# A change to a kernel

A Trainium2 kernel in raw Bass. Each change is traced through the code before it is run; then its result is given, and at the end why.

## The inputs

The reference program's inputs, by name, type and shape:

~~~text
x: float32 [4, 256, 256]
fside_BxSxS_0: float32 [4, 256, 256]
cond_512: float32 [4, 64]
L0_cond_w: float32 [256]
L0_cond_u: float32 [256]
L0_attn_W: float32 [256, 256]
L0_attn_g1: float32 [16]
L0_attn_g2: float32 [16]
L0_attn_g3: float32 [16]
L0_cond2_w: float32 [256]
L0_cond2_u: float32 [256]
L0_ffn_weight: bfloat16 [256, 256]
L0_ffn_bias: bfloat16 [256]
L1_cond_w: float32 [256]
L1_cond_u: float32 [256]
L1_attn_w_q: float32 [256, 256]
L1_attn_w_k: float32 [256, 256]
L1_attn_w_v: float32 [256, 256]
L1_attn_w_o: float32 [256, 256]
L1_cond2_w: float32 [256]
L1_cond2_u: float32 [256]
L1_ffn_w1: float32 [1024, 256]
L1_ffn_w2: float32 [256, 1024]
~~~

## The kernel

This version passes the check below. Parts that the changes do not touch are left out, as marked.

~~~python
from contextlib import ExitStack
import numpy as np
import concourse.bass as bass
from concourse import mybir
ALU = mybir.AluOpType
ACT = mybir.ActivationFunctionType
AX = mybir.AxisListType.X
F32 = mybir.dt.float32
BF16 = mybir.dt.bfloat16
F16 = mybir.dt.float16
UP = 1024.0
FP8 = mybir.dt.float8e4
P = 128
B, T, C = 4, 256, 256
HALF = C // P
TT = T // P
SEG = HALF * T
N = B * SEG
H, D = 16, 16
SLOT = 32
CH = 4
PAIRS = H // 2
# ... lines 23 to 33 left out
STEPS = [
# ... lines 35 to 43 left out
    "qkproj_done", "vproj_done", "v_ones", "rope_done", "qkp_done", "v1_done", "qtr_done", "qTb_done", "ktr_done",
    "kT1_done", "kTb_done", "mx_mm_done", "negmax_done", "qre_done", "qT1_done", "s1_done", "e1_done",
# ... lines 46 to 50 left out
def build(nc, xT_d, kT_d, vec_d, cond_d, gains_d, gcol_d, attn0_d, attn0p_d, ffn0_d, bias0_d, attn1_d, w1_d, w2_d,
          ident_d, rope_d, out_d):
    ctx = ExitStack()
    with ctx:
        def sb(name, shape, dt=F32):
            return ctx.enter_context(nc.sbuf_tensor(name, shape, dt))
        S = {n: ctx.enter_context(nc.semaphore(n)) for n in LOADS + STEPS}
# ... lines 58 to 96 left out
        kpf = sb("kp", [P, 2 * 2 * TT * H * SLOT])
        kp = kpf[:].rearrange("p (n r s) -> p n r s", n=2, s=SLOT)
        WIDE = 3 * D
        kv = kpf[:, 0:2 * TT * H * WIDE].rearrange("p (n r s) -> p n r s", n=2, s=WIDE)
        TP = [sb(f"TP{i}", [P, CH, T]) for i in range(4)]
# ... lines 102 to 117 left out
        def f16(i, half):
            return TP[i][:].rearrange("p c t -> p (c t)").bitcast(F16)[:, half * CH * T:(half + 1) * CH * T] \
                .rearrange("p (c t) -> p c t", c=CH)
# ... lines 121 to 125 left out
        bfv = E[:, 4:6].rearrange("p n i c -> p (n i c)").bitcast(BF16).rearrange("p (n c t) -> p n c t", n=4, c=CH)
        qTb = [bfv[:, 0], bfv[:, 1]]
        kTb = [bfv[:, 2], bfv[:, 3]]
        rot1 = [G[1][:, i * SEG:(i + 1) * SEG].rearrange("p (h d) -> p h d", d=D) for i in range(2)]
        rot2 = [G[1][:, (2 + i) * SEG:(3 + i) * SEG].rearrange("p (h d) -> p h d", d=D) for i in range(2)]
        w1a = G[0][:, :].rearrange("p (h n c) -> p h n c", h=HALF, n=4)
        otile = ek[:, 0:2 * C].rearrange("p (i c) -> p i c", i=2)
        xq8 = E[:, 0, 0, :].bitcast(FP8)
        y8 = E[:, 1, :, :].rearrange("p r c -> p (r c)").bitcast(BF16).rearrange("p (b c) -> p b c", b=B)
        w1f = G[3][:, :]
        w2f = wide[:, 0:HALF * HID]
        w1q = wq[:, 0]
        w2q = wq[:, 1]
        wjunk = E[:, 4].rearrange("p i c -> p (i c)").bitcast(BF16)
        x3tok = [G[2][:, i * SEG:(i + 1) * SEG].rearrange("p (u c) -> p u c", u=TT) for i in range(B)]
        xrnd = [ekv[:, i * SEG:(i + 1) * SEG].rearrange("p (u c) -> p u c", u=TT) for i in range(2)]
        xqb = [mid[:, 0, i, 0:SEG // 2].bitcast(BF16).rearrange("p (u c) -> p u c", u=TT) for i in range(2)]
        xqT = [bwd[:, 0, i // 2, (i % 2) * SEG // 2:(i % 2 + 1) * SEG // 2].bitcast(BF16)
               .rearrange("p (u k t) -> p u k t", u=TT, k=HALF) for i in range(B)]
        hrelu = [fwd[:, 1 + i].rearrange("p n c -> p (n c)") for i in range(2)]
        hsq = [ek[:, SEG:3 * SEG], mid[:, 1].rearrange("p n c -> p (n c)")]
        hqb = [kT[:, i * HID // 2:(i + 1) * HID // 2].bitcast(BF16) for i in range(2)]
        hqT = [kT[:, HID + i * HID // 2:HID + (i + 1) * HID // 2].bitcast(BF16) for i in range(2)]
        PS = ctx.enter_context(nc.psum_tensor("PS", [P, 4, 512], F32))
        PM = ctx.enter_context(nc.psum_tensor("PM", [P, 2, 512], F32))
        PO = ctx.enter_context(nc.psum_tensor("PO", [P, 2, 512], F32))
        def seg(b, lo=0, n=SEG):
            return slice(b * SEG + lo, b * SEG + lo + n)
        def wkv_at(n):
            return n // B, n % B, n % RING
        RAMP = 2
        BEFORE = 3 * B - 1
        FILL = (2, 2, 1, 2, 1, 2, 2, 1)
        PART_AT = {}
        for at in range(B * PAIRS):
            for _ in range(FILL[at % PAIRS]):
# ... lines 162 to 168 stand in the diff
            return [key for key, at in PART_AT.items() if at == p]
        def steps0(p, part, lag):
            return [n for n in range(RAMP, BEFORE) if PART_AT[n, part] + lag == p]
        def steps1(p, i, lag=0):
            return [n for n, at in LATE.items() if at[i] + lag == p]
        def prep(p, lag):
            return [b for b, at in PREP.items() if at + lag == p]
        def added(n):
            return 16 * len([m for m in range(1, n + 1) if m % 2 == n % 2])
# ... lines 178 to 194 stand in the diff
        def hid_bank(t):
            return 0 if t >= TILES - 2 and t % 2 else 2
        def tiles(table, p):
            return [t for t, at in enumerate(table) if at == p]
        def again_at(p):
            q, odd = divmod(p + 2, 2)
            return [] if odd or not 0 <= q < B * CH else [divmod(q, CH)]
        def turny_at(p):
            return tiles(TURNY_AT, p)
        def downs(p):
            return len([t for t in range(4) if DOWN_AT[t] < p])
        PO1, DOWN_USES = {}, {}
        for p in SLOTS1:
            for b in turny_at(p):
                PO1["rows", b] = len(PO1)
            for key in again_at(p):
                PO1[("again",) + key] = len(PO1)
            for t in tiles(TURN_AT, p):
                PO1["hidden", t] = len(PO1)
            for b in tiles(X_AT, p):
                PO1["x", b] = len(PO1)
            for t in tiles(DOWN_AT, p):
                DOWN_USES[t] = len(PO1)
        block = ctx.enter_context(nc.Block())
        @block.sync
        def _(sp):
            sp.dma_start(cond[:], cond_d.partition_broadcast(P)).then_inc(S["ld_cond"], 16)
            sp.dma_start(kT[:, seg(0)], kT_d[:, seg(0)]).then_inc(S["ld_k0"], 16)
            sp.dma_start(vec[:], vec_d).then_inc(S["ld_vec"], 16)
            for b in range(2):
                sp.dma_start(xT[:, seg(b)], xT_d[:, seg(b)]).then_inc(S[f"ld_x{b}"], 16)
            sp.dma_start(gcol[:], gcol_d).then_inc(S["ld_gcol"], 16)
# ... lines 227 to 248 left out
        def _(pool):
# ... lines 250 to 263 left out
                nc.gpsimd.dma_start(fwd[:, r], bwd[:, o], accum_op=ALU.add).then_inc(S[f"back_added{o}"], 16)
            nc.gpsimd.memset(lnmin[:], 2.0 ** -60).then_inc(S["ln_bias"], 1)
            nc.gpsimd.memset(epsc[:], EPS_RMS).then_inc(S["pads_set"], 1)
            for i in range(2):
                nc.gpsimd.memset(DT[i][:, 0:SEG + 1:T], 0.0).then_inc(S["decay_edge"], 1)
            nc.gpsimd.memset(bwd[:, :, :, SEG - 1:SEG], 0.0).then_inc(S["decay_edge"], 1)
            pool.wait_ge(S["cond_tanh"], 1)
            nc.gpsimd.tensor_scalar(fb[:], cth[:], 0.05, 0.45, ALU.mult, ALU.add).then_inc(S["decay_ready"], 1)
            link(nc.gpsimd.tensor_scalar(dtf[:], cth[:], 0.25, 0.75, ALU.mult, ALU.add))
            pool.wait_ge(S["decay_exp"], 2)
            for l in range(LAYERS):
                nc.gpsimd.tensor_tensor(dec[:, l], dw[:, l, None, :].broadcast_to([P, B, HALF]),
                                        dtf[:, :, None].broadcast_to([P, B, HALF]),
                                        ALU.mult).then_inc(S["decay_ready"], 1)
            nc.gpsimd.memset(kv[:, :, :, 2 * D:WIDE], 1.0).then_inc(S["pads_set"], 1)
            nc.gpsimd.memset(ones[:], 1.0).then_inc(S["pads_set"], 1)
            nc.gpsimd.memset(vr[:, 0, :, D:2 * D], 0.0).then_inc(S["pads_set"], 1)
            nc.gpsimd.memset(vr[:, 1, :, 0:D], 0.0).then_inc(S["pads_set"], 1)
            add_mid(1)
            add_back(1)
            for n in range(RAMP, BEFORE):
                add_mid(n)
                add_back(n)
            pool.wait_ge(S["kp_clear"], 1)
            half = slice(0, P // 2), slice(P // 2, P)
            kq, kk = slice(0, TT * H), slice(TT * H, 2 * TT * H)
            link(nc.gpsimd.memset(kp[:, :, kk, D:D + 1], 1.0))
            for u in range(TT):
                at = D + 1 + u
                link(nc.gpsimd.memset(kp[half[1], :, TT * H + u * H:TT * H + (u + 1) * H, at:at + 1], BLOCKED))
                link(nc.gpsimd.memset(kp[half[0], :, u * H:(u + 1) * H, at:at + 1], 1.0))
            pool.wait_ge(S["wq_done"], 2)
            nc.gpsimd.memset(vt[:, :, :, D:2 * D], 1.0).then_inc(S["v_ones"], 1)
# ... lines 297 to 307 stand in the diff
                        for n, rows in enumerate((kq, kk)):
                            dst = kp[:, b % 2, rows, :][:, u * H:(u + 1) * H, 0:D]
                            nc.gpsimd.tensor_tensor(dst, rot1[u][:, n * H:(n + 1) * H, :],
                                                    rot2[u][:, n * H:(n + 1) * H, :],
                                                    ALU.add).then_inc(S["qkp_done"], 1)
                for n in steps1(p, 1):
                    add_mid(n)
                for n in steps1(p, 2):
                    add_back(n)
        @block.scalar
        def _(act):
            nc.scalar.preload_act_table_set("exp_and_others")
            def tanh(s, b):
                if s == 0:
                    act.wait_ge(S[f"ld_x{b}"], 16)
                else:
                    act.wait_ge(S["x_done"], B * (s - 1) + b + 1)
                if s == 1:
                    act.wait_ge(S["proj0_done"], b + 1)
                if s == 2:
                    act.wait_ge(S["xq8_done"], b + 1)
                if s == 3:
                    act.wait_ge(S["vproj_done"], b + 1)
                nc.scalar.activation(sg[:, seg(b)], xT[:, seg(b)], ACT.Tanh, scale=0.5).then_inc(S["tanh_done"], 1)
            def prepare(n):
                l, b, r = wkv_at(n)
                if n == 2:
                    act.wait_ge(S["num_early"], 1)
                elif n > 2:
                    act.wait_ge(S[f"mid_added{n % 2}"], added(n - 2))
                for h in range(HALF):
                    nc.scalar.activation(mid[:, n % 2, 0, h * T:(h + 1) * T], kT[:, seg(b, h * T, T)], ACT.Exp,
                                         bias=vec[:, 1, l, h:h + 1]).then_inc(S["prep_done"], 1)
# ... lines 341 to 347 left out
            def wkv(n):
                l, b, r = wkv_at(n)
                if n == 0:
                    act.wait_ge(S["den_early"], 1)
                else:
                    act.wait_ge(S[f"back_added{n % 2}"], added(n))
                nc.scalar.activation(fwd[:, r, 0], fwd[:, r, 0], ACT.Ln, bias=lnmin[:]).then_inc(S["ln_done"], 1)
                act.wait_ge(S["ln_done"], n + 1)
                nc.scalar.activation(fwd[:, r, 0], fwd[:, r, 0], ACT.Exp, scale=-1.0).then_inc(S["rec_done"], 1)
            for b in range(B):
# ... lines 358 to 370 left out
                if b == 1:
                    nc.scalar.preload_act_table_set("natural_log_exp_and_others")
                    act.wait_ge(S["ln_bias"], 1)
                    wkv(0)
# ... lines 375 to 397 left out
            def kT_copy(b, k):
                act.wait_ge(S["ktr0_done"], HALF * b + k + 1)
                if b >= 2:
                    act.wait_ge(S["qk0_done"], PAIRS * (b - 2) + 4 * k + 4)
# ... lines 402 to 429 left out
            for p in range(SLOTS0):
                b, j = divmod(p, PAIRS)
                if p < B * PAIRS:
# ... lines 433 to 437 left out
                if p == 1:
                    weight_abs(1)
                    wkv(1)
                if j == 2 and 1 <= b <= B:
                    yT_copy(b - 1, "ytr0_done", "out0_done", "yT0_done", gv[:])
                if p % 2 == 0 and 0 <= p // 2 - 1 < B * CH:
# ... lines 444 to 454 left out
                for n in steps0(p, 4, 3):
                    wkv(n)
# ... lines 457 to 460 left out
                if p == 28:
                    prepare(BEFORE)
# ... lines 463 to 466 left out
            act.wait_ge(S["vcols_done"], B * CH)
            act.wait_ge(S["decay_edge"], 3)
            nc.scalar.activation(kp[:, :, :, D:SLOT].rearrange("p n r s -> p (n r) s"),
# ... lines 470 to 503 left out
            def again_copy(b, c):
                act.wait_ge(S["qre_done"], CH * b + c + 1)
                if b >= 2:
                    act.wait_ge(S["s1_done"], 2 * PAIRS * (b - 1))
                nc.scalar.activation(qT1[b % 2][:, c, :], PO[:, 1, 0:T], ACT.Copy).then_inc(S["po1_free"], 1)
            def v1_copy(b):
                act.wait_ge(S["vproj_done"], b + 1)
                act.wait_ge(S["wq_done"], 2)
                if b >= 3:
                    act.wait_ge(S["pv1_done"], CH * (b - 2))
                nc.scalar.activation(vt[:, b % 3, :, 0:D], (PS[:, 3, :], PM[:, 0, :])[b > 0].rearrange("p (h d) -> p h d", d=D),
                                     ACT.Copy).then_inc(S["v1_done"], 1)
            def qTb_copy(b):
                act.wait_ge(S["qtr_done"], b + 1)
                if b >= 2:
                    act.wait_ge(S["mx_mm_done"], PAIRS * (b - 1))
                nc.scalar.activation(qTb[b % 2], PM[:].rearrange("p k (c t) -> p (k c) t", t=T),
                                     ACT.Copy).then_inc(S["qTb_done"], 1)
            def kT1_copy(b):
                act.wait_ge(S["ktr_done"], b + 1)
                if b >= 3:
                    act.wait_ge(S["s1_done"], 2 * PAIRS * (b - 2))
                if b >= 2:
                    act.wait_ge(S["mx_mm_done"], PAIRS * (b - 1))
                rows = (PS[:, 0:2], PM[:])[b > 0]
                if b >= 1:
                    nc.scalar.activation(kTb[b % 2], rows.rearrange("p k (c t) -> p (k c) t", t=T),
                                         ACT.Copy).then_inc(S["kTb_done"], 1)
                else:
                    act.wait_ge(S["kTb_done"], 1)
                nc.scalar.activation(kT1[b % 3][:], rows.rearrange("p k (c t) -> p (k c) t", t=T),
                                     ACT.Copy).then_inc(S["kT1_done"], 1)
            for p in SLOTS1:
                b, j = p // PAIRS, p % PAIRS
                if 0 <= p < B * PAIRS:
                    if p >= 4:
                        act.wait_ge(S["pv1_done"], (p - 4) // 2 + 1)
                    for i in range(2):
                        act.wait_ge(S["s1_done"], 2 * p + i + 1)
                        nc.scalar.activation(E[:, p % 4, i, 0:384], PS[:, i, 0:384], ACT.Exp,
                                             scale=QSCALE).then_inc(S["e1_done"], 1)
                for bb in turny_at(p):
                    yT1_copy(bb)
                for bb, c in again_at(p):
                    again_copy(bb, c)
                if p % 2 == 0 and 0 <= (p - 2) // 2 < B * CH:
                    rows_copy((p - 2) // 2, 0, "pv1_done", "turned1_done", "rows1_done")
                for t in tiles(TURN_AT, p):
                    hqT_copy(t)
                if j == 1 and b + 1 < B:
                    v1_copy(b + 1)
                if j == 2 and b + 1 < B:
                    qTb_copy(b + 1)
                if j == 3 and b + 1 < B:
                    kT1_copy(b + 1)
# ... lines 559 to 568 stand in the diff
                    square(t)
                for n in steps1(p, 0, -1):
                    prepare(n)
        @block.vector
        def _(dve):
            count = [0]
            def link(ins):
                count[0] += 1
                ins.then_inc(S["dve_chain"], 1)
                dve.wait_ge(S["dve_chain"], count[0])
            def gate(n):
                l, b, r = wkv_at(n)
                dve.wait_ge(S["rec_done"], n + 1)
                if n == 0:
                    dve.wait_ge(S["num_early"], 1)
                nc.vector.scalar_tensor_tensor(G[l][:, seg(b)], fwd[:, r, 0], 1e8, fwd[:, r, 1], ALU.min,
                                               ALU.mult).then_inc(S["gate_ready"], 1)
            def inputs(n):
                l, b, r = wkv_at(n)
                if l == 0:
                    dve.wait_ge(S["ek_raw"], b + 1)
                    dve.wait_ge(S["decay_ready"], 1)
                    link(nc.vector.tensor_scalar(ek[:, seg(b)], ek[:, seg(b)], EXP30, None, ALU.min))
                    nc.vector.scalar_tensor_tensor(ekv[:, seg(b)], kT[:, seg(b)], fb[:, b:b + 1], ek[:, seg(b)],
                                                   ALU.mult, ALU.mult).then_inc(S["ekv_done"], 1)
                dve.wait_ge(S["prep_done"], 3 * n + 2)
                nc.vector.tensor_scalar(mid[:, n % 2, 0], mid[:, n % 2, 0], EXP30, None,
                                        ALU.min).then_inc(S["m_done"], 1)
                dve.wait_ge(S["m_done"], n + 1)
                nc.vector.scalar_tensor_tensor(mid[:, n % 2, 1], kT[:, seg(b)], fb[:, b:b + 1], mid[:, n % 2, 0],
                                               ALU.mult, ALU.mult).then_inc(S["mv_done"], 1)
            def ahead(n, i):
                l, b, r = wkv_at(n)
# ... lines 602 to 608 left out
            def behind(n, i):
                l, b, r = wkv_at(n)
                if n >= 3:
                    dve.wait_ge(S[f"back_added{n % 2}"], added(n - 2))
                src = (ek, ekv)[i]
                nc.vector.tensor_tensor_scan(bwd[:, n % 2, i, 0:SEG - 1][:, ::-1], src[:, seg(b, 1, SEG - 1)][:, ::-1],
                                             DT[n % 2][:, 1:SEG][:, ::-1], 0.0, ALU.add,
                                             ALU.mult).then_inc(S["scan_done"], 1)
# ... lines 617 to 622 left out
            def gated(s, b):
                dve.wait_ge(S["tanh_done"], B * s + b + 1)
                dve.wait_ge(S["gate_ready"], B * s + b + 1)
                nc.vector.scalar_tensor_tensor(sg[:, seg(b)], sg[:, seg(b)], 1.0, G[s][:, seg(b)], ALU.add,
                                               ALU.mult).then_inc(S["a_done"], 1)
# ... lines 628 to 631 left out
            def normed(b):
                dve.wait_ge(S["rs0_done"], 2 * b + 2)
                if b >= 2:
                    dve.wait_ge(S["ktr0_done"], HALF * (b - 1))
                    dve.wait_ge(S["pv0_done"], CH * (b - 1))
# ... lines 637 to 656 left out
            behind(0, 0)
            summed(0, 0, "den_early")
            ahead(0, 1)
            behind(0, 1)
            summed(0, 1, "num_early")
            gate(0)
            gated(0, 0)
# ... lines 664 to 679 left out
            behind(1, 0)
            behind(1, 1)
            low_parts(0, 0)
            low_parts(0, 1)
            def links(q):
                b, c = divmod(q, CH)
# ... lines 686 to 699 left out
                dst = vr[:, q % 2].rearrange("p (v g) e -> p v g e", v=TT)[:, :, :, (q % 2) * D:(q % 2 + 1) * D]
                nc.vector.tensor_tensor(dst, src, rec[:, :, :, None].broadcast_to([P, TT, 4, D]),
# ... lines 702 to 720 left out
            for p in range(SLOTS0):
                b, j = divmod(p, PAIRS)
                for bb in prep(p, 4):
                    normed(bb)
                for i, (n, part) in enumerate(parts(p)):
# ... lines 726 to 729 left out
                    else:
                        behind(n, part - 3)
                    if i == 0 and p % 2 == 1 and 0 <= (p - 3) // 2 < B * CH:
# ... lines 733 to 735 left out
                    if i == 0 and p == 2:
                        gate(1)
                        gated(0, 1)
# ... lines 739 to 742 left out
                if not parts(p) and p % 2 == 1 and 0 <= (p - 3) // 2 < B * CH:
                    links((p - 3) // 2)
                for n in steps0(p, 4, 4):
                    gate(n)
                for bb in prep(p, 0):
                    if bb > 1:
                        gated(0, bb)
# ... lines 750 to 764 left out
                if p == 30:
                    inputs(BEFORE)
                if p in (31, 32):
                    ahead(BEFORE, p - 31)
                if p == 34:
                    for bb in range(B - 1):
                        gated(1, bb)
                        largest(bb)
            gated(1, B - 1)
# ... lines 774 to 777 left out
            link(nc.vector.tensor_scalar(sc8[:, 3:4], sc8[:, 3:4], EPS_Q8, None, ALU.max))
            nc.vector.tensor_tensor(sc8[:, 5:6], sc8[:, 2:3], sc8[:, 3:4], ALU.mult)
            link(nc.vector.reciprocal(sc8[:, 7:8], sc8[:, 3:4]))
            for b in range(B):
                nc.vector.tensor_scalar(xq8[:, seg(b)], sg[:, seg(b)], sc8[:, 7:8], None,
                                        ALU.mult, saturate=False).then_inc(S["xq8_done"], 1)
            behind(BEFORE, 0)
            def biased(b):
                dve.wait_ge(S["y8_done"], b + 1)
                for h in range(HALF):
                    link(nc.vector.tensor_scalar(y8[:, b, h * T:(h + 1) * T], y8[:, b, h * T:(h + 1) * T],
                                                 bias8[:, h:h + 1], None, ALU.add))
            def summed8(b):
                nc.vector.tensor_tensor(xT[:, seg(b)], xT[:, seg(b)], y8[:, b], ALU.add).then_inc(S["x_done"], 1)
            biased(0)
            summed8(0)
            biased(1)
            gated(2, 0)
            summed8(1)
            for b in range(2, B):
                biased(b)
                summed8(b)
            def rotary(b, u):
                ps = PM[:, u, :].rearrange("p (h d) -> p h d", d=D)
                swapped = PM[:, u, :].rearrange("p (h a e) -> p h a e", a=2, e=D // 2)[:, :, ::-1, :]
                dve.wait_ge(S["qkproj_done"], TT * b + u + 1)
                if b >= 1:
                    dve.wait_ge(S["qkp_done"], 2 * (TT * (b - 1) + u + 1))
                rows = 2 * H
                first = nc.vector.tensor_tensor(rot1[u], ps, rope[:, u, 0, None, :].broadcast_to([P, rows, D]), ALU.mult)
                sines = rope[:, u, 1, :].rearrange("p (a e) -> p a e", a=2)
                nc.vector.tensor_tensor(rot2[u].rearrange("p h (a e) -> p h a e", a=2), swapped,
# ... lines 810 to 818 stand in the diff
            def negmax(n):
                b, j = divmod(n, PAIRS)
                dve.wait_ge(S["mx_mm_done"], n + 1)
                if j == 0:
                    dve.wait_ge(S["qtr_done"], b + 1)
                for u, (lo, hi) in enumerate(((0, P), (P, 3 * P))):
                    at0 = max_bank(n)
                    nc.vector.tensor_reduce(kp[:, b % 2, u * H + 2 * j:u * H + 2 * j + 2, D], PS[:, at0:at0 + 2, lo:hi], AX,
                                            ALU.max, negate=True).then_inc(S["negmax_done"], 1)
            def heads_out(q):
                b, c = divmod(q, CH)
                rows = PO[:, 0, T:2 * T].rearrange("p (u g e) -> p u g e", u=TT, g=4)
                dve.wait_ge(S["turned1_done"], q + 1)
                link(nc.vector.reciprocal(rrec[:, q % 4].rearrange("p g u -> p u g"), rows[:, :, :, D]))
                if b >= 1 and c == 0:
                    dve.wait_ge(S["ytr1_done"], b)
                nc.vector.tensor_tensor(ytok[:, :, c * 64:(c + 1) * 64].rearrange("p u (g d) -> p u g d", g=4),
                                        rows[:, :, :, 0:D],
                                        rrec[:, q % 4].rearrange("p g u -> p u g")[:, :, :, None]
                                        .broadcast_to([P, TT, 4, D]), ALU.mult).then_inc(S["y1_done"], 1)
            def gated_rows(b):
                dve.wait_ge(S["tanh_done"], 3 * B + b + 1)
                dve.wait_ge(S["g3_done"], b + 1)
                nc.vector.scalar_tensor_tensor(sg[:, seg(b)], sg[:, seg(b)], 1.0, G[3][:, seg(b)], ALU.add,
                                               ALU.mult).then_inc(S["a_done"], 1)
            def quantise(b):
                f = fs[:, b]
                if b >= 2:
                    dve.wait_ge(S["xqtr_done"], b - 1)
                dve.wait_ge(S["a_done"], 3 * B + b + 1)
                a = sg[:, seg(b)].rearrange("p (u c) -> p u c", u=TT)
                link(nc.vector.tensor_reduce(f[:, 0], a, AX, ALU.max, apply_absolute_value=True))
                link(nc.vector.tensor_scalar(f[:, 1], f[:, 0], EPS_BIT, None, ALU.max))
# ... lines 852 to 858 left out
            def xqT_copy(b):
                dve.wait_ge(S["xqtr_done"], b + 1)
                nc.vector.tensor_copy(xqT[b].rearrange("p u k t -> p (u k t)"),
                                      PO[:, 1, 0:SEG // 2].bitcast(BF16)).then_inc(S["po1_free"], 1)
                f = fs[:, b]
                link(nc.vector.tensor_scalar(f[:, 4], f[:, 1], wsc[:, 2:3], 1.0 / 127.0, ALU.mult, ALU.mult))
                link(nc.vector.tensor_tensor(f[:, 5], f[:, 4], f[:, 4], ALU.mult))
# ... lines 866 to 876 left out
                dve.wait_ge(S["relu_done"], t + 1)
                link(nc.vector.tensor_tensor(f[:, 7], f[:, 6], f[:, 6], ALU.mult))
                link(nc.vector.tensor_scalar(f[:, 8], f[:, 7], f[:, 5], EPS_BIT, ALU.mult, ALU.max))
                link(nc.vector.reciprocal(f[:, 9], f[:, 8]))
                link(nc.vector.tensor_scalar(f[:, 10], f[:, 9], f[:, 5], 127.0, ALU.mult, ALU.mult))
            def hidden_q(t):
                b, u = divmod(t, TT)
                dve.wait_ge(S["sqr_done"], t + 1)
                if t >= 2:
                    dve.wait_ge(S["hqtr_done"], t - 1)
                nc.vector.tensor_scalar(hqb[t % 2], hsq[t % 2], fs[:, b, 10, u:u + 1], 128.0, ALU.mult,
                                        ALU.add).then_inc(S["hq_done"], 1)
            def final(t):
                b, u = divmod(t, TT)
                f = fs[:, b, :, u:u + 1]
                link(nc.vector.tensor_scalar(f[:, 11], f[:, 8], wsc[:, 3:4], 1.0 / 127.0, ALU.mult, ALU.mult))
                dve.wait_ge(S["ffn1_done"], t + 1)
                dve.wait_ge(S["x3_done"], b + 1)
                if t >= 2:
                    dve.wait_ge(S[f"stored{t % 2}"], 16 * (t // 2))
                nc.vector.scalar_tensor_tensor(otile[:, t % 2], PO[:, 1 if t < 4 else 0, 0:C], fs[:, b, 11, u:u + 1], x3tok[b][:, u],
                                               ALU.mult, ALU.add).then_inc(S["res_done"], 1)
            for p in SLOTS1:
                b, j = p // PAIRS, p % PAIRS
                if 0 <= p + LEAD < B * PAIRS:
                    negmax(p + LEAD)
                if p % 2 == 1 and 0 <= (p - 3) // 2 < B * CH:
                    heads_out((p - 3) // 2)
                if p == -PAIRS:
                    dve.wait_ge(S["ld_rope"], 16)
                for t in tiles(ROT_AT, p):
                    rotary(t // TT, t % TT)
                if p == -PAIRS:
# ... lines 910 to 916 stand in the diff
                    row_scales(t)
                for bb in tiles(X_AT, p):
                    xqT_copy(bb)
                for bb in tiles(ROWS_AT, p):
                    quantise(bb)
                for t in tiles(DOWN_AT, p):
                    final(t)
                if p == -PAIRS + 3:
# ... lines 925 to 946 stand in the diff
                pe.wait_ge(S["a_done"], b + 1)
                if b == 0:
                    pe.wait_ge(S["ld_attn0"], 16)
                else:
                    pe.wait_ge(S["qT0_done"], 4 * b - 2)
                for u in range(TT):
                    for k in range(HALF):
                        ins = nc.tensor.matmul(PM[:, 0, u * C:(u + 1) * C], sg[:, seg(b, k * T + u * P, P)],
                                               w0[:, 0, k, :], start=(k == 0), stop=(k == HALF - 1))
                ins.then_inc(S["proj0_done"], 1)
            def turn0(b, k):
                if k == 0:
                    pe.wait_ge(S["k0_done"], b + 1)
                elif b >= 2:
                    pe.wait_ge(S["x_done"], b - 1)
                for c in (2 * k, 2 * k + 1):
                    for u in range(TT):
                        at = (c % 2) * T + u * P
                        for g in range(4):
                            ins = nc.tensor.matmul(PM[SLOT * g:SLOT * (g + 1), k, at:at + P],
                                                   kv[:, b % 2, u * H + 4 * c + g, 0:SLOT], ident[:],
                                                   start=True, stop=True)
                ins.then_inc(S["ktr0_done"], 1)
            def turn(b, first, done, wait):
                for s, n in wait:
                    pe.wait_ge(S[s], n)
                for c in range(CH):
                    for u in range(TT):
                        src = kp[:, b % 2, first + u * H + 4 * c:first + u * H + 4 * c + 4, :]
                        at = (c % 2) * T + u * P
                        ins = nc.tensor.transpose(PM[:, c // 2, at:at + P], src.rearrange("p g s -> p (g s)"), ident[:])
                ins.then_inc(S[done], 1)
            def scores0(p):
                b, j = divmod(p, PAIRS)
# ... lines 981 to 993 left out
            def values0(q):
                b, c = divmod(q, CH)
# ... lines 996 to 1060 left out
            for p in range(SLOTS0):
                b, j = divmod(p, PAIRS)
                if p < B * PAIRS:
                    scores0(p)
                if j == 2 and 1 <= b <= B:
                    turn_y(b - 1, "ytr0_done", [("y0_done", CH * b), ("qT0_done", 4 * min(b + 1, B))])
                if p % 2 == 0 and 0 <= (p - 2) // 2 < B * CH:
                    values0((p - 2) // 2)
                if p % 2 == 0 and 0 <= (p - 4) // 2 < B * CH:
                    columns0((p - 4) // 2)
                if p % 2 == 1 and 0 <= (p - 3) // 2 < B * CH:
# ... lines 1072 to 1120 left out
            def project_v(b):
                if b == 0:
                    pe.wait_ge(S["y8_done"], B)
                else:
                    pe.wait_ge(S["rope_done"], TT * b + 1)
# ... lines 1126 to 1131 left out
            def turn_both():
                pe.wait_ge(S["v_ones"], 1)
                for u in range(TT):
                    pe.wait_ge(S["qkp_done"], 2 * u + 2)
                    for at0, first, done in ((PS[:, 0:2], TT * H, "ktr_done"), (PM[:], 0, "qtr_done")):
                        if u == 0:
                            if first == 0:
                                pe.wait_ge(S["rope_done"], TT)
                            else:
                                pe.wait_ge(S["y8_done"], 2)
                        for c in range(CH):
                            src = kp[:, 0, first + u * H + 4 * c:first + u * H + 4 * c + 4, :]
# ... lines 1144 to 1149 left out
            def maxima(n):
                b, j = divmod(n, PAIRS)
# ... lines 1152 to 1164 left out
                rounded = [t for t, at in enumerate(HID_AT) if at < n - LEAD]
# ... lines 1166 to 1176 left out
            def scores1(p):
                b, j = divmod(p, PAIRS)
# ... lines 1179 to 1195 left out
            def values1(q):
                b, c = divmod(q, CH)
# ... lines 1198 to 1203 left out
                for v, q0, col in ((0, 0, 0), (1, P, 2 * P)):
                    for g in range(4):
                        ins = nc.tensor.matmul(PO[SLOT * g:SLOT * (g + 1), 0, q0:T], vt[:, b % 3, v * H + 4 * c + g, :],
                                               E[:, (2 * q + g // 2) % 4, g % 2, col:col + T - q0],
                                               start=(v == 0), stop=(v == TT - 1))
                ins.then_inc(S["pv1_done"], 1)
            def free1(key, down):
                pe.wait_ge(S["po1_free"], PO1[key])
                if down:
                    pe.wait_ge(S["res_done"], down)
            def turn_again(b, c):
                pe.wait_ge(S["negmax_done"], 2 * (PAIRS * b + 2 * c + 2))
                free1(("again", b, c), downs(PAIRS * b + 2 * c - 2))
                for u in range(TT):
                    src = kp[:, b % 2, u * H + 4 * c:u * H + 4 * c + 4, :]
                    ins = nc.tensor.transpose(PO[:, 1, u * P:(u + 1) * P], src.rearrange("p g s -> p (g s)"), ident[:])
                ins.then_inc(S["qre_done"], 1)
            def turn_y1(b):
                pe.wait_ge(S["y1_done"], CH * (b + 1))
                free1(("rows", b), downs(TURNY_AT[b]))
                for h in range(HALF):
                    for u in range(TT):
                        ins = nc.tensor.transpose(PO[:, 1, h * T + u * P:h * T + (u + 1) * P],
                                                  ytok[:, u, h * P:(h + 1) * P], ident[:])
                ins.then_inc(S["ytr1_done"], 1)
            def turn_gates(b):
                pe.wait_ge(S["gate_ready"], 3 * B + b + 1)
                pe.wait_ge(S["kT1_done"], min(b + 3, B))
                if b >= 1:
                    pe.wait_ge(S["g3_done"], b)
                for u in range(TT):
                    for k in range(HALF):
# ... lines 1236 to 1242 stand in the diff
                for u in range(TT):
                    for k in range(HALF):
# ... lines 1245 to 1250 stand in the diff
                        ins = nc.tensor.matmul(PM[:, 1, u * C:(u + 1) * C], yT[:, k, u * P:(u + 1) * P],
                                               w1a[:, k, 3, :], start=False, stop=(k == HALF - 1), skip_group_check=True)
                ins.then_inc(S["out1_done"], 1)
            def turn_x(b):
                pe.wait_ge(S["xqb_done"], b + 1)
                free1(("x", b), downs(X_AT[b]))
                for u in range(TT):
                    for k in range(HALF):
                        at = (u * HALF + k) * P
                        ins = nc.tensor.transpose(PO[:, 1, 0:SEG // 2].bitcast(BF16)[:, at:at + P],
                                                  xqb[b % 2][:, u, k * P:(k + 1) * P], identb[:])
                ins.then_inc(S["xqtr_done"], 1)
            def hidden(t):
                b, u = divmod(t, TT)
                pe.wait_ge(S["po1_free"], PO1["x", b] + 1)
                pe.wait_ge(S["wq_done"], 2)
                pe.wait_ge(S["negmax_done"], 2 * min(HID_AT[t] + LEAD + 1, B * PAIRS))
                if hid_bank(t) == 0:
                    pe.wait_ge(S["e1_done"], 2 * B * PAIRS)
                if t >= 1:
                    pe.wait_ge(S["relu_done"], t - (hid_bank(t) != hid_bank(t - 1)))
                for n in range(2):
                    for k in range(HALF):
                        ins = nc.tensor.matmul(PS[:, hid_bank(t) + n, :], xqT[b][:, u, k, :],
                                               w1q[:, k * HID + n * 512:k * HID + (n + 1) * 512],
                                               start=(k == 0), stop=(k == HALF - 1))
                ins.then_inc(S["hid_done"], 1)
            def turn_hidden(t):
                pe.wait_ge(S["hq_done"], t + 1)
                free1(("hidden", t), downs(TURN_AT[t]))
                for k in range(HID // P):
                    ins = nc.tensor.transpose(PO[:, 1, :].bitcast(BF16)[:, k * P:(k + 1) * P],
                                              hqb[t % 2][:, k * P:(k + 1) * P], identb[:])
                ins.then_inc(S["hqtr_done"], 1)
            def down(t):
# ... lines 1286 to 1289 left out
                else:
                    pe.wait_ge(S["y1_done"], B * CH)
                if t >= 1:
                    pe.wait_ge(S["res_done"], t)
                for k in range(HID // P):
                    ins = nc.tensor.matmul(PO[:, bank, 0:C], hqT[t % 2][:, k * P:(k + 1) * P], w2q[:, k * C:(k + 1) * C],
                                           start=(k == 0), stop=(k == HID // P - 1))
                ins.then_inc(S["ffn1_done"], 1)
            for p in SLOTS1:
                b, j = p // PAIRS, p % PAIRS
                if 0 <= p < B * PAIRS:
                    scores1(p)
                for bb in turny_at(p):
                    turn_y1(bb)
                if 0 <= p + LEAD < B * PAIRS:
                    maxima(p + LEAD)
                for bb, c in again_at(p):
                    turn_again(bb, c)
                if p % 2 == 0 and 0 <= (p - 2) // 2 < B * CH:
                    values1((p - 2) // 2)
                if p % 2 == 1 and 0 <= (p - 3) // 2 < B * CH:
                    turn_rows((p - 3) // 2, 0, "rows1_done", "turned1_done")
                for t in tiles(QK_AT, p):
                    project_qk(t // TT, t % TT)
                if j == 1 and b + 1 < B:
                    project_v(b + 1)
                if p == -PAIRS + 2:
                    turn_both()
                if j == 2 and 0 < b + 1 < B:
                    turn(b + 1, 0, "qtr_done", [("qkp_done", 2 * TT * (b + 2)), ("v1_done", b + 2),
                                                ("rope_done", TT * (b + 2)), ("v_ones", 1)])
                if j == 3 and 0 < b + 1 < B:
# ... lines 1322 to 1327 stand in the diff
                    pe.wait_ge(S["g3_done"], 2)
                    whole(PM[:, 0], 2)
                if p in (36, 38, 40, 41):
                    pe.wait_ge(S["g3_done"], B)
                    whole(PM[:, 0], 3)
                for t in tiles(TURN_AT, p):
                    turn_hidden(t)
                for bb in tiles(X_AT, p):
                    turn_x(bb)
                for t in tiles(HID_AT, p):
                    hidden(t)
                for t in tiles(DOWN_AT, p):
                    down(t)
def _channel_major(a):
    return np.ascontiguousarray(a.transpose(2, 0, 1).reshape(HALF, P, B, T).transpose(1, 2, 0, 3)).reshape(P, N)
def _by_rows(a, k):
    return a.reshape(k, P, -1).transpose(1, 0, 2)
def _rope_tables():
    t = np.arange(T, dtype=np.float32)
    inv = (np.float32(1.0) / np.float32(10000.0) ** (np.arange(0, D, 2, dtype=np.float32) / np.float32(D)))
    f = np.outer(t, inv.astype(np.float32)).astype(np.float32)
    cos, sin = np.cos(f), np.sin(f)
    both = np.stack([np.concatenate([cos, cos], 1), np.concatenate([-sin, sin], 1)], 1)
    return np.ascontiguousarray(both.reshape(TT, P, 2, D).transpose(1, 0, 2, 3).astype(np.float32))
def kernel(x, fside_BxSxS_0, cond_512, L0_cond_w, L0_cond_u, L0_attn_W, L0_attn_g1, L0_attn_g2, L0_attn_g3,
           L0_cond2_w, L0_cond2_u, L0_ffn_weight, L0_ffn_bias, L1_cond_w, L1_cond_u, L1_attn_w_q, L1_attn_w_k,
           L1_attn_w_v, L1_attn_w_o, L1_cond2_w, L1_cond2_u, L1_ffn_w1, L1_ffn_w2):
    import concourse.bacc as bacc
    from concourse.bass_utils import run_bass_kernel_spmd
    A = np.asarray
    vec = np.stack([A(v) for v in (L0_cond_w, L0_cond2_w, L1_cond_w, L1_cond2_w,
                                   L0_cond_u, L0_cond2_u, L1_cond_u, L1_cond2_u)])
    gcol = np.zeros((4, 2, D, 4), np.float32)
# ... lines 1361 to 1388 left out
~~~

## The check

Each version is built for the chip and then run in the instruction-level simulator with its race detector on. The run must end, and the outputs must be finite and agree with the reference within bounds. A version can fail by a data race, a semaphore race, a deadlock, NaN or inf, wrong values, a read of memory that it has not written, or a refusal by the build. The simulator fills memory that was never written with NaN and refuses most reads of bytes that still belong to an earlier tile.

## Change 1, to the kernel above

~~~diff
--- before.py
+++ after.py
@@ -162,7 +162,7 @@
                 n, part = divmod(len(PART_AT), 5)
                 if n + RAMP < BEFORE:
                     PART_AT[n + RAMP, part] = at
-        LATE = {BEFORE + 1: (0, 0, 1, 4, 5), BEFORE + 2: (2, 3, 4, 7, 8),
+        LATE = {BEFORE + 1: (1, 1, 2, 5, 6), BEFORE + 2: (3, 4, 5, 8, 9),
                 BEFORE + 3: (5, 6, 7, 10, 11), BEFORE + 4: (8, 9, 10, 13, 14)}
         PREP = {1: 1, 2: PAIRS, 3: 2 * PAIRS}
         def parts(p):
@@ -178,17 +178,19 @@
         SLOTS0 = B * PAIRS + 7
         TILES = B * TT
         LEAD = 4
-        HID_AT = (17, 19, 25, 27, 31, 32, 38, 39)
-        SQUARE_AT = (17, 19, 25, 27, 31, 32, 38, 39)
-        TURN_AT = (21, 23, 29, 31, 33, 36, 40, 41)
-        DOWN_AT = (22, 24, 30, 32, 34, 38, 40, 41)
+        HID_AT = (17, 19, 25, 27, 31, 34, 38, 39)
+        SQUARE_AT = (17, 19, 25, 27, 33, 34, 38, 39)
+        ROUND_AT = (18, 20, 26, 28, 33, 35, 39, 40)
+        TURN_AT = (21, 23, 29, 31, 36, 37, 40, 41)
+        DOWN_AT = (22, 24, 30, 33, 36, 38, 40, 41)
         PROJ_AT = (13, 21, 28, 35)
+        STATE_AT = (13, 21, 28, 33)
         ROWS_AT = (15, 23, 29, 36)
-        X_AT = (16, 24, 30, 37)
+        X_AT = (16, 24, 30, 38)
         G3_AT = (12, 20, 28, 30)
         TURNY_AT = (11, 19, 27, 34)
-        QK_AT = (-PAIRS, -PAIRS, 0, 1, 7, 8, 15, 16)
-        ROT_AT = (-PAIRS, -PAIRS, 0, 1, 8, 9, 16, 17)
+        QK_AT = (-PAIRS, -PAIRS, 0, 1, 6, 7, 14, 15)
+        ROT_AT = (-PAIRS, -PAIRS, 0, 1, 7, 8, 15, 16)
         SLOTS1 = range(-PAIRS, DOWN_AT[-1] + 1)
         def max_bank(n):
             return 0 if n == 1 else 2
@@ -297,11 +299,10 @@
             add_mid(BEFORE)
             add_back(BEFORE)
             for p in SLOTS1:
-                for b in range(1, B):
+                for b in range(2, B):
                     if p != ROT_AT[TT * b]:
                         continue
-                    if b >= 2:
-                        pool.wait_ge(S["qre_done"], CH * (b - 1))
+                    pool.wait_ge(S["qre_done"], CH * (b - 1))
                     link(nc.gpsimd.memset(kp[:, b % 2, kq, D:D + 1], 0.0))
                     for u in range(TT):
                         pool.wait_ge(S["rope_done"], TT * b + u + 1)
@@ -559,10 +560,11 @@
                 for bb in tiles(G3_AT, p):
                     g3_copy(bb)
                 for n in steps1(p, 3):
-                    if n == BEFORE + 1:
-                        nc.scalar.preload_act_table_set("natural_log_exp_and_others")
-                        wkv(BEFORE)
                     wkv(n)
+                if p == 2:
+                    wkv(BEFORE)
+                if p == -PAIRS:
+                    nc.scalar.preload_act_table_set("natural_log_exp_and_others")
                 for bb in tiles(PROJ_AT, p):
                     tanh_rows(bb)
                 for t in tiles(SQUARE_AT, p):
@@ -810,9 +812,9 @@
                                         sines[:, None].broadcast_to([P, rows, 2, D // 2]),
                                         ALU.mult).then_inc(S["rope_done"], 1)
                 link(first)
-                if b == 0:
-                    dve.wait_ge(S["rope_done"], u + 1)
-                    dst = kp[:, 0].rearrange("p (n u h) s -> p n u h s", n=2, u=TT)[:, :, u, :, 0:D]
+                if b <= 1:
+                    dve.wait_ge(S["rope_done"], TT * b + u + 1)
+                    dst = kp[:, b].rearrange("p (n u h) s -> p n u h s", n=2, u=TT)[:, :, u, :, 0:D]
                     nc.vector.tensor_tensor(dst, rot1[u].rearrange("p (n h) d -> p n h d", n=2),
                                             rot2[u].rearrange("p (n h) d -> p n h d", n=2),
                                             ALU.add).then_inc(S["qkp_done"], 2)
@@ -910,7 +912,7 @@
                     behind(BEFORE, 1)
                 for bb in tiles(PROJ_AT, p - 1):
                     gated_rows(bb)
-                for t in tiles(HID_AT, p - 1):
+                for t in tiles(ROUND_AT, p):
                     hidden_q(t)
                 for t in tiles(HID_AT, p):
                     relu(t)
@@ -925,22 +927,22 @@
                     dve.wait_ge(S["ktr_done"], 1)
                     nc.vector.tensor_copy(kTb[0], PS[:, 0:2].rearrange("p k (c t) -> p (k c) t",
                                                                        t=T)).then_inc(S["kTb_done"], 1)
-                if p in (-2, 5, 13):
-                    gated(2, {-2: 1, 5: 2, 13: 3}[p])
+                if p in (-2, 4, 12):
+                    gated(2, {-2: 1, 4: 2, 12: 3}[p])
+                if p == 3:
+                    gate(BEFORE)
                 for n in steps1(p, 4):
-                    if n == BEFORE + 1:
-                        gate(BEFORE)
                     gate(n)
                 for n in steps1(p, 0):
                     inputs(n)
+                for n in steps1(p, 2, 1):
+                    behind(n, 1)
                 for n in steps1(p, 1):
                     ahead(n, 0)
                 for n in steps1(p, 1, 1):
                     ahead(n, 1)
                 for n in steps1(p, 2):
                     behind(n, 0)
-                for n in steps1(p, 2, 1):
-                    behind(n, 1)
         @block.tensor
         def _(pe):
             def project0(b):
@@ -1236,7 +1238,7 @@
                         at = u * C + k * P
                         ins = nc.tensor.transpose(PM[:, 0, at:at + P], G[3][:, seg(b, k * T + u * P, P)], ident[:])
                 ins.then_inc(S["g3tr_done"], 1)
-            def project_rows(b):
+            def state_rows(b):
                 pe.wait_ge(S["kT1_done"], min(b + 3, B))
                 if b >= 1:
                     pe.wait_ge(S["x3_done"], b)
@@ -1245,6 +1247,7 @@
                         at = u * C + k * P
                         nc.tensor.matmul(PM[:, 1, at:at + P], xT[:, seg(b, k * T + u * P, P)], ident[:],
                                          start=(u == 0 and k == 0), stop=False, skip_group_check=True)
+            def project_rows(b):
                 pe.wait_ge(S["po1_free"], PO1["rows", b] + 1)
                 for u in range(TT):
                     for k in range(HALF):
@@ -1322,6 +1325,8 @@
                     turn(b + 1, TT * H, "ktr_done", [("qTb_done", b + 2)])
                 for bb in tiles(G3_AT, p):
                     turn_gates(bb)
+                for bb in tiles(STATE_AT, p):
+                    state_rows(bb)
                 for bb in tiles(PROJ_AT, p):
                     project_rows(bb)
                 if p in (23, 24, 25, 26, 27):
~~~

### Trace

1. Hunks in order.
   - LATE: layer-3 steps n=12 and n=13 each move one slot later.
   - Tables: HID_AT, SQUARE_AT, TURN_AT, DOWN_AT, X_AT, QK_AT and ROT_AT change; ROUND_AT and STATE_AT are new. They set the order around PS, PM, PO, po1_free, hid_done, relu_done and sqr_done.
   - Pool: batch 1 leaves the rotary sum and the memset of column D in kp.
   - ACT: wkv(11) goes to slot 2, and the table preload to slot -8.
   - DVE rotary: batch 1 writes kp[:, 1] and raises qkp_done by 2.
   - DVE: hidden_q follows ROUND_AT.
   - DVE: gated(2, b) moves to slots 4 and 12, gate(11) to slot 3, and `behind(n, 1)` stands before the `ahead` calls.
   - PE: project_rows splits into state_rows and project_rows, called by STATE_AT and PROJ_AT.

2. LATE. BEFORE = 3*4-1 = 11. For n=12, `prepare` falls in slot 0, `inputs` and ahead(12,0) in 1, ahead(12,1) and behind(12,0) in 2, behind(12,1) in 3. For n=13 the scans are ahead at 4 and 5, behind at 5 and 6. For n=14 they are ahead at 6 and 7, behind at 7 and 8. Could scan_done count in another order than by n? Slot 6 holds behind(13,1) and ahead(14,0). The moved loop puts behind(13,1) first, so all four scans of 13 precede those of 14. n=15 has 9, 10, 10, 11. The count stays in order of n.

3. ACT wkv(11) at slot 2 waits for `back_added1`. Pool issues add_back(11) before its SLOTS1 loop, and behind(11,1) runs at DVE slot -8, so nothing loops back. gate(11) at DVE slot 3 waits rec_done 12, and wkv(12) comes at slot 5. Rec_done rises in order 12, 13. The Trainium skill lists exp and ln together in the natural-log-exp set, so Exp, Copy and Ln after the slot -8 preload are not obviously starved; placement of further loads is not shown.

4. Batch 1 rotary. qkp_done before: DVE 2 per u for b=0 (4 in all), Pool 2 per u after. Now DVE gives 2 per u for b=0 and b=1 (8 in all), and Pool continues from b=2. Waits: rotary(1,0) wants 2, rotary(2,0) wants 2*(2+0+1)=6, turn(1) wants 8. The totals match. rot1[u] is written by `first` and linked through dve_chain, and rot2 by the rope_done wait `TT * b + u + 1`, before the sum. At b=2 Pool waits rope_done 5, so its sum starts after DVE's rotary. Column D of kp[:, 1] query rows: who makes it zero now? The wait on kp_clear and the activation over `kp[:, :, :, D:SLOT]` cover both halves n, and batch 0 has no memset either; the operands of that activation are in part left out. No printed line shows a nonzero value there.

5. QK_AT 6, 7 with ROT_AT 7, 8. Pool for b=2 at slot 7 waits qre_done 4; turn_again(0,3) is at slot p with (p+2)/2=3, which is 4. For b=3 at slot 15 it waits 8; key (1,3) is at slot 12. PE reaches both before. Most waits of project_qk are left out.

6. State rows. STATE_AT = (13, 21, 28, 33), PROJ_AT = (13, 21, 28, 35). For b=3 the group in PM bank 1 opens at 33 with start=True and closes at 35. Could another start clear bank 1's bits between? Slots 33 to 35 print only `whole(PM[:, 0], 3)` from slot 36, and turn and project_qk end by slot 19. hidden uses PS and turn_y1 uses PO. Nothing printed touches PM[:, 1] there. state_rows(3) waits x3_done 3, and G3/PROJ for b=2 were at 28. This closes on the printed users of the bank.

7. ROUND_AT against SQUARE_AT and TURN_AT. t=0: hidden 17, square 17, round 18, turn 21. t=4: hidden 31, square 33, round 33, turn 36, down 36. t=5: 34, 34, 35, 37, 38. hidden_q(5) waits hqtr_done 4, and turn_hidden(3) is at 31. hidden_q(4) at DVE 33 waits sqr_done 5, which needs square(4) on ACT at 33 and relu(4) on DVE at 31. hidden(5) waits relu_done 5, from slot 31. At slot 36, turn_hidden(4) on PE precedes down(4), with hqT_copy(4) on ACT between. These run forward.

8. X_AT against HID_AT. Pairs by batch: x 16 with hidden 17, 24 with 25, 30 with 31, and now x 38 with hidden t=6 at 38 (before: 37 and 38). Does one slot suffice? On PE the order in the slot is turn_hidden, `turn_x(bb)`, `hidden(t)`, so turn_x(3) issues before hidden(6). hidden(6) begins `pe.wait_ge(S["po1_free"], PO1["x", b] + 1)` with b=3. The increment for that use is in xqT_copy, `.then_inc(S["po1_free"], 1)`, on DVE.

9. The DVE order inside slot 38. The hunk ends with `for t in tiles(HID_AT, p): relu(t)`, the next printed line is `row_scales(t)` in the same loop, and then `for bb in tiles(X_AT, p): xqT_copy(bb)`. Counting file lines from 916 to the next hunk at 925 leaves no hidden line between them. So DVE runs relu(6), row_scales(6), then xqT_copy(3).

10. Can DVE get past relu(6)? The body of relu is left out. row_scales waits `relu_done, t + 1` = 7 and so needs relu(6), whose input is the PS output of hidden(6); the semaphore for it is hid_done 7. hidden(6) waits for po1_free. row_scales(6) also reads f[:, 5], which only xqT_copy(3) writes for batch 3.

11. Can po1_free reach PO1["x", 3]+1 another way? PO1 numbers the rows, again, hidden and x uses in slot order, and each of these gives one increment. Uses after x of batch 3 are the hidden turns 6 and 7 at slots 40 and 41, and both need hq_done 7 or 8, hence relu(6). Exactly PO1["x", 3] increments come before it, one short. The ring is DVE relu(6) -> PE hidden(6) -> DVE xqT_copy(3), which stands behind relu(6) in the same queue. ScalarE and VectorE queues are strict FIFO by the Trainium skill's TensorE page, so xqT_copy(3) cannot overtake.

12. Weighing. The ring in slot 38 holds on every schedule. The remaining places (counts of qkp_done, scans, PM bank 1, rounding) show no fault in printed lines. The one unseen link is the wait in relu on hid_done, which the data flow requires. The forecast is that the run stops at slot 38, with DVE, PE and then ACT waiting.

Verdict before the run: it deadlocks (chance of passing: 4 in 100).

### Result

The version deadlocked.

~~~text
DeadlockException: Deadlock detected!
simulate(): machine quiescent with 5 timeline(s) still parked — deadlock:
  Core 0: ACT waits for DVE, DVE waits for PE, PE waits for ACT.
  Core 0: ACT is stuck at I-1023 (EventSemaphore, just before kernel.py:490): relu_done (Sem213) is 6 and must be >= 7. DVE I-2046 (TensorScalarPtr, kernel.py:874) would add 1, but comes 1 instruction after I-2045, where DVE is stuck; 1 more instruction would add to it.
  Core 0: DVE is stuck at I-2045 (EventSemaphore, just before kernel.py:874): hid_done (Sem212) is 6 and must be >= 7. PE I-4150 (Matmult, kernel.py:1277) would add 1, but comes 5 instructions after I-4145, where PE is stuck; 1 more instruction would add to it.
  Core 0: PE is stuck at I-4145 (EventSemaphore, just before kernel.py:1277): po1_free (Sem209) is 29 and must be >= 30. ACT I-1030 (Activation, kernel.py:484) would add 1, but comes 5 instructions after I-1023, where ACT is stuck; 2 more instructions would add to it.
  Core 0: PL is stuck at I-4237 (EventSemaphore, just after kernel.py:311): barrier_Pool_Activation_PE_DVE_SP_gather (Sem96) is 0 and must be >= 4. ACT I-4228 (Drain, just after kernel.py:484) would add 1, but comes 9 instructions after I-1023, where ACT is stuck; 3 more instructions would add to it.
  Core 0: SP is stuck at I-85 (DMACopy, kernel.py:247): res_done (Sem220) is 5 and must be >= 6. DVE I-2067 (TensorScalarPtr, kernel.py:899) would add 1, but comes 13 instructions after I-2045, where DVE is stuck; 2 more instructions would add to it.
~~~

## Trying a fix

Steps 8 to 11 found it: hid_done 6 of 7 holds DVE, po1_free 29 of 30 holds PE; ACT's relu_done 6 of 7 follows. `X_AT` ending in 38 set it off. xqT_copy(3) must precede relu(6); slot 37 supplies that, and the other pairs already do.

~~~diff
--- before.py
+++ after.py
@@ -187,5 +187,5 @@
         STATE_AT = (13, 21, 28, 33)
         ROWS_AT = (15, 23, 29, 36)
-        X_AT = (16, 24, 30, 38)
+        X_AT = (16, 24, 30, 37)
         G3_AT = (12, 20, 28, 30)
         TURNY_AT = (11, 19, 27, 34)
~~~

xqT_copy(3) then runs before relu(6) and supplies po1_free 30. Slot 37 also turns hidden tile 5, but both PO1 and PE put that turn first, so the numbering is unchanged. quantise(3) at slot 36 still precedes turn_x(3), and final(3) at 33 meets the res_done wait. Slots 39 to 41 run forward in the printed order. What remains is a fault in left-out lines or wrong values that the stop hid. Chance of passing: 88 in 100.

The patched version passed the check.

The run confirms that slot 37 ends the deadlock; it does not prove each hunk alone, and the patched version was not run on a chip. The patch cures the fault by taking back one table entry, so `turn_x(3)` loses the extra slot after `quantise(3)`. By the printed lines, calling `xqT_copy` ahead of the `relu` loop on DVE would be another place to mend, with the entry kept.

## Why change 1 failed

The code decides this: a wait cannot be met by an increment that stands later on the queue that is stuck behind it. For `po1_free` the message names an increment on ACT, in a left-out line; by the count of step 11 it belongs to a later hidden turn, and `xqT_copy(3)` on DVE is among the "2 more instructions". Before the change the slot gap protected these lines, since the x copy of each batch had an earlier slot than that batch's first hidden tile. A chip would hang too: the Trainium skill's page on debugging hangs names an unsatisfiable set of semaphore waits among the usual causes of a hang.

The trace in hindsight. The forecast of the deadlock was right, and steps 8 to 11 decided it. Step 10 inferred the wait on `hid_done` in `relu`, whose body is left out; the message confirms it.

Steps 3, 4 and 5 left open the table loads, column D of `kp[:, 1]` and the waits of `project_qk`. The patched version keeps those edits, so the check found no fault there. Step 6 rested on the printed users of the bank.

To carry over. When a table edit puts two stages that had separate slots into one slot, compare the order of their calls on every engine. The copy that frees or feeds a matmul must be issued before the same engine waits for that matmul.
